# A change to a kernel

A Trainium2 kernel in raw Bass. Each change is traced through the code before it is run; then its result is given, and at the end why.

## The kernel

This version passes the check below.

~~~python
import itertools
from contextlib import ExitStack
import concourse.bass as bass
from concourse import mybir
F32 = mybir.dt.float32
F32R = mybir.dt.float32r
I32 = mybir.dt.int32
ALU = mybir.AluOpType
ACTF = mybir.ActivationFunctionType
AX = mybir.AxisListType
def autoint(nc, X, table, WQ, WK, WV, WR, W1, b1, W2, b2, W3, b3, Wlin, out):
    BATCH, F = X.shape
    VOCAB = table.shape[0] // F
    D = table.shape[1]
    L = WQ.shape[0]
    H = 2
    DH = D // H
    N1, N2 = W1.shape[1], W2.shape[1]
    TB = 128
    TILES = BATCH // TB
    NP = TB // 2
    UP = 8
    C = UP * F
    UL = NP // UP
    NU = L * UL
    TOTAL = TILES * NU
    XC = NP * F
    FC = (F + 1) // 2
    LASTW = (F - 2 * (FC - 1)) * D
    BK = 4
    NB = FC // BK
    ER = 10
    HF = H * F
    FOLDS = (F - 1).bit_length()
    KR = 64 + F
    W = 512
    KC = N1 // 128
    EAT = W - TB
    G = UP
    SR = 256
    YR = HF + D
    VS = 3
    PS = 2
    XS = 5
    EXP_AT, PV_AT, NEW_AT = 1, 2, 3
    LEAD = 2
    STEPS = TOTAL + NEW_AT + 1
    H1T_AT = FC - 1
    L2_PARTS = [range(0, KC // 2)] + [range(c, c + 1) for c in range(KC // 2, KC)]
    L2_AT = H1T_AT + 1
    CONVERT_AHEAD = 2
    CR = 3
    WS = 4
    L2_LAST = L2_AT + len(L2_PARTS) - 1
    SUM_AT = 0
    W3_AT = 2
    NEXT = 17
    FIELDS_AT = [2, 2, 2, 2, 2, 2, 2, 2, 1, 2, 0, 2, 0, 2, 2, 0, 2, 2, 2, 0, 2, 2, 2, 2]
    FIRST_FIELDS_AT = [10] + 9 * [2] + [1, 2, 1, 2, 2, 1, 2]
    SHUFFLE_AT = {8: 0, 10: 1, 12: 2, 15: 3, 19: 4}
    LAG = NU - NEXT
    GATHERED = list(itertools.accumulate(FIELDS_AT[NEXT:] + FIELDS_AT[:NEXT]))
    FIRST_GATHERED = list(itertools.accumulate(FIRST_FIELDS_AT))
    def chunk_steps(gathered, first, start):
        steps = []
        for n in range(FC):
            ready = first + next(i for i, done in enumerate(gathered) if done >= min(2 * n + 2, F)) + 1
            steps.append(max(ready, steps[-1] + 1 if steps else start))
        return steps
    CHUNK_STEPS = chunk_steps(GATHERED, -LAG, -3)
    FIRST_CHUNK_STEPS = chunk_steps(FIRST_GATHERED, 0, 0)
    def chunk_at(s):
        if s in FIRST_CHUNK_STEPS:
            return 1, FIRST_CHUNK_STEPS.index(s)
        for t in (s // NU + 1, s // NU + 2):
            at = s - (t - 1) * NU
            if 1 < t < TILES and at in CHUNK_STEPS:
                return t, CHUNK_STEPS.index(at)
        return None
    def fields_at(s):
        if s < len(FIRST_GATHERED):
            return 1, range(FIRST_GATHERED[s] - FIRST_FIELDS_AT[s], FIRST_GATHERED[s])
        t, i = (s + LAG) // NU + 1, (s + LAG) % NU
        n = FIELDS_AT[s % NU]
        return (t, range(GATHERED[i] - n, GATHERED[i])) if 1 < t < TILES else (t, range(0))
    ctx = ExitStack()
    with ctx:
        def sb(name, shape, dt=F32):
            return ctx.enter_context(nc.sbuf_tensor(name, shape, dt))
        def bank(name):
            return ctx.enter_context(nc.psum_tensor(name, [128, W], F32))
        def sem(name):
            return ctx.enter_context(nc.semaphore(name))
        ident = sb("ident", [128, 128])
        ones_c = sb("ones_c", [128, 1])
        w_hi = sb("w_hi", [128, L, 3 * 128], F32R)
        w_lo = sb("w_lo", [128, L, 3 * 128], F32R)
        w1_hi = sb("w1_hi", [128, FC, N1], F32R)
        w1_lo = sb("w1_lo", [128, FC, N1], F32R)
        w2 = sb("w2", [128, KC, N2])
        b1_b = sb("b1_b", [128, N1])
        b2_b = sb("b2_b", [128, N2])
        w3_b = sb("w3_b", [128, N2])
        b3_b = sb("b3_b", [128, 1])
        wl_in = sb("wl_in", [F, 2, D])
        wl = sb("wl", [128, F])
        idx_in = sb("idx_in", [128, TILES, F], I32)
        f_off = sb("f_off", [128, F], I32)
        idx_t = sb("idx_t", [128, 2, F], I32)
        emb = sb("emb", [128, ER, 2 * D])
        embT = sb("embT", [128, 2, FC, TB])
        c_hi = sb("c_hi", [128, CR, TB], F32R)
        c_lo = sb("c_lo", [128, CR, TB], F32R)
        xs = sb("xs", [128, 2, XC])
        w1_in = xs[:, 1, 0:WS * N1].rearrange("q (s n) -> q s n", n=N1)
        x_hi = sb("x_hi", [128, XS, C], F32R)
        x_lo = sb("x_lo", [128, XS, C], F32R)
        w_all = embT[:, 1].rearrange("q c b -> q (c b)")[:, 0:L * (3 * 128 + D)].rearrange("q (l c) -> q l c", l=L)
        yv = sb("yv", [128, L, UP, YR])
        v_sb = sb("v_sb", [KR, VS, H, G, DH])
        v_x = sb("v_x", [KR, VS, G, DH])
        mx = sb("mx", [KR, G, H])
        sd = sb("sd", [KR, G, H, F])
        pe_sb = sd
        den = sb("den", [KR, G, H])
        rd = sb("rd", [KR, G, H])
        pn = sb("pn", [KR, PS, G, H, 64])
        pt = sb("pt", [KR, G, 2, F])
        red = sb("red", [128, TILES * NP])
        w_in = red[0:D, 0:2 * L * D].rearrange("q (k d) -> q k d", d=D)
        wT = red[0:D, 2 * L * D:4 * L * D].rearrange("q (k d) -> q k d", d=D)
        h1 = sb("h1", [128, N1])
        h1T = sb("h1T", [128, KC, 128])
        h2 = sb("h2", [128, N2])
        h2w = sb("h2w", [128, N2])
        dnn = sb("dnn", [128, TILES])
        att_o = sb("att_o", [128, TILES])
        dnn_o = sb("dnn_o", [128, TILES])
        tot = sb("tot", [128, TILES])
        y_out = sb("y_out", [TILES, 128])
        X0, X1, Ob, Mb = (bank(n) for n in ("X0", "X1", "Ob", "Mb"))
        XB = [X0, X1]
        SV = ctx.enter_context(nc.psum_tensor("SV", [128, 4 * W], F32))
        sv_regions = SV[0:KR, :].rearrange("q (g w) -> q g w", w=SR)
        sv_scores = sv_regions[:, :, 0:HF].rearrange("q g (h f) -> q g h f", f=F)
        sv_values = sv_regions[:, :, HF:HF + D].rearrange("q g (h c) -> q h g c", c=DH)
        ld_w = sem("ld_w")
        ld_i = sem("ld_i")
        ld_d = sem("ld_d")
        pre_pool = sem("pre_pool")
        pre_dve = sem("pre_dve")
        pre_pe = sem("pre_pe")
        weights_ready = sem("weights_ready")
        ld_w1 = [sem(f"ld_w1_{k}") for k in range(WS)]
        w1_hi_ready = sem("w1_hi_ready")
        w1_lo_ready = sem("w1_lo_ready")
        c_hi_ready = sem("c_hi_ready")
        c_lo_ready = sem("c_lo_ready")
        idx_ready = sem("idx_ready")
        idx_copied = sem("idx_copied")
        gathered = [sem(f"gathered{k}") for k in range(2 * ER)]
        first_tr_ps = sem("first_tr_ps")
        first_embT = sem("first_embT")
        tr_ps = sem("tr_ps")
        embT_ready = sem("embT_ready")
        shuffled = sem("shuffled")
        l1_ps = sem("l1_ps")
        h1_ready = sem("h1_ready")
        h1T_ps = sem("h1T_ps")
        h1T_ready = sem("h1T_ready")
        l2_ps = sem("l2_ps")
        h2_ready = sem("h2_ready")
        h2w_ready = sem("h2w_ready")
        lin_mult = sem("lin_mult")
        lin_sum = sem("lin_sum")
        dchain = sem("dchain")
        xh_ready = sem("xh_ready")
        xl_ready = sem("xl_ready")
        y_ps = sem("y_ps")
        y_ready = sem("y_ready")
        sv_ps = sem("sv_ps")
        v_ready = sem("v_ready")
        v_moved = [sem(f"v_moved{k}") for k in range(VS)]
        mx_ready = sem("mx_ready")
        sd_ready = sem("sd_ready")
        e_ready = sem("e_ready")
        den_ready = sem("den_ready")
        rd_ready = sem("rd_ready")
        pn_ready = sem("pn_ready")
        t_ps = sem("t_ps")
        pt_ready = sem("pt_ready")
        o_ps = sem("o_ps")
        x_new = sem("x_new")
        fin_pe = sem("fin_pe")
        fin_dve = sem("fin_dve")
        fin_act = sem("fin_act")
        stored = sem("stored")
        LD_W = 16 * (2 + 2 * L + 2 * L + 2)
        LD_D = 16 * 5
        block = ctx.enter_context(nc.Block())
        def regions(j):
            return slice(j * (G // 2), (j + 1) * (G // 2))
        def landed(eng, t, f):
            at = f % (2 * ER)
            eng.wait_ge(gathered[at], 16 * (t * len(range(at, F, 2 * ER)) + f // (2 * ER) + 1))
        def chunk_count(t, n):
            return (t - 1) * FC + n + 1
        def layer_of(u):
            return (u % NU) // UL
        def tile_step(s):
            return s // NU, s % NU
        def outputs(u):
            return u // NU * (NU - UL) + min(u % NU + 1, NU - UL)
        def last_outputs(u):
            return u // NU * UL + max(u % NU + 1 - (NU - UL), 0)
        def x_buffer(l):
            return min(l, 1)
        def weighted_outputs(u):
            return xs[:, 1, layer_cols(u)].rearrange("q (p f) -> q p f", f=F)
        def converted_at(s):
            t, n = tile_step(s + CONVERT_AHEAD + 1)
            return (t, n) if n < FC and t < TILES else None
        def chunk_embedded(eng, t, n):
            if t > 0:
                eng.wait_ge(embT_ready, chunk_count(t, n))
            else:
                eng.wait_ge(first_embT, n // BK + 1)
        def layer_cols(u):
            return slice((u % UL) * C, (u % UL + 1) * C)
        def x_pair(u, e, p):
            at = (u % UL) * C + p * F
            return xs[64 * e:64 * e + D, x_buffer(layer_of(u)), at:at + F]
        def at_least(eng, semaphore, value):
            if value > 0:
                eng.wait_ge(semaphore, value)
        @block.sync
        def _(sp):
            sp.dma_start(idx_in[:], X.rearrange("(t p) f -> p t f", p=TB)).then_inc(ld_i, 16)
            sp.dma_start(w_in[:, 0:L, :], WQ.rearrange("l d c -> d l c")).then_inc(ld_w, 16)
            sp.dma_start(w_in[:, L:2 * L, :], WK.rearrange("l d c -> d l c")).then_inc(ld_w, 16)
            sp.wait_ge(pre_pool, 1)
            for l in range(L):
                for e in range(2):
                    lo = 64 * e
                    sp.dma_start(w_all[lo:lo + D, l, 256 + lo:256 + lo + D], WR[l]).then_inc(ld_w, 16)
                    sp.dma_start(w_all[lo:lo + D, l, 384:384 + D], WV[l]).then_inc(ld_w, 16)
            for e in range(2):
                sp.dma_start(wl_in[:, e, :], Wlin.rearrange("(f d) o -> f (d o)", f=F)).then_inc(ld_w, 16)
            sp.dma_start(w2[:], W2.rearrange("(c p) n -> p c n", p=128)).then_inc(ld_d, 16)
            sp.dma_start(b1_b[:], b1[None, :].to_broadcast([128, N1])).then_inc(ld_d, 16)
            sp.dma_start(b2_b[:], b2[None, :].to_broadcast([128, N2])).then_inc(ld_d, 16)
            sp.dma_start(w3_b[:], W3.rearrange("n o -> o n").to_broadcast([128, N2])).then_inc(ld_d, 16)
            sp.dma_start(b3_b[:], b3[None, :].to_broadcast([128, 1])).then_inc(ld_d, 16)
            for n in range(FC):
                w = LASTW if n == FC - 1 else 128
                at_least(sp, w1_lo_ready, n - WS + 1)
                sp.dma_start(w1_in[0:w, n % WS, :], W1[n * 128:n * 128 + w, :]).then_inc(ld_w1[n % WS], 16)
            for u in range(TOTAL):
                sp.wait_ge(v_ready, u + 1)
                for b in range(2):
                    lo, hi = 64 * b, 64 * (1 - b)
                    sp.dma_start(v_x[hi:hi + F, u % VS, :, :], v_sb[lo:lo + F, u % VS, 1 - b, :, :]).then_inc(v_moved[u % VS], 16)
            sp.wait_ge(fin_act, 1)
            sp.dma_start(out.rearrange("(t p) o -> t (p o)", p=128), y_out[:]).then_inc(stored, 16)
            sp.wait_ge(stored, 16)
        def shuffle(eng, t, k, e, odd):
            n = BK - 1 if odd and k == NB - 1 else BK
            src = embT[64 * odd:64 * odd + D, t % 2, k * BK:k * BK + n, NP * e:NP * (e + 1)]
            dst = xs[64 * e:64 * e + D, 0, :].rearrange("q (p f) -> q f p", f=F)
            f0 = 2 * BK * k + odd
            return eng.tensor_copy(dst[:, f0:f0 + 2 * (n - 1) + 1:2, :], src)
        @block.gpsimd
        def _(pool):
            nc.gpsimd.memset(w_all, 0.0).then_inc(pre_pool, 1)
            nc.gpsimd.iota(f_off[:], pattern=[[VOCAB, F]], base=0, channel_multiplier=0).then_inc(pre_pool, 1)
            nc.gpsimd.memset(ident[:], 0.0).then_inc(pre_pool, 1)
            pool.wait_ge(pre_pool, 3)
            nc.gpsimd.affine_select(out=ident[:], in_=ident[:], compare_op=ALU.not_equal, fill=1.0, base=0,
                                    pattern=[[-1, 128]], channel_multiplier=1).then_inc(pre_pool, 1)
            nc.gpsimd.memset(pn[:], 0.0).then_inc(pre_pool, 1)
            def gather(t, f):
                n = f // 2
                if f == 0:
                    nc.gpsimd.tensor_copy(idx_t[:, t % 2, :], idx_in[:, t, :]).then_inc(idx_copied, 1)
                    pool.wait_ge(idx_copied, t + 1)
                before = t * FC + n - ER
                if f % 2 == 0 and 0 <= before < FC:
                    pool.wait_ge(first_tr_ps, before // BK + 1)
                elif f % 2 == 0 and before >= FC:
                    pool.wait_ge(tr_ps, before - FC + 1)
                nc.gpsimd.indirect_dma_start(
                    out=emb[:, n % ER, f % 2 * D:(f % 2 + 1) * D], out_offset=None, in_=table,
                    in_offset=bass.IndirectOffsetOnAxis(ap=idx_t[:, t % 2, f:f + 1], axis=0),
                ).then_inc(gathered[f % (2 * ER)], 16)
            def shuffle_for(t, k):
                pool.wait_ge(embT_ready, (t - 1) * FC + BK * (k + 1))
                pool.wait_ge(sv_ps, 2 * ((t - 1) * NU + UL))
                pool.wait_ge(xl_ready, (t - 1) * NU + UL)
                for e in range(2):
                    for odd in range(2):
                        pool.wait_ge(shuffled, t * NB * 4 + k * 4 + e * 2 + odd)
                        shuffle(nc.gpsimd, t, k, e, odd).then_inc(shuffled, 1)
                pool.wait_ge(shuffled, t * NB * 4 + k * 4 + 4)
            pool.wait_ge(idx_ready, 1)
            for f in range(F):
                gather(0, f)
            pool.wait_ge(first_tr_ps, NB)
            for s in range(TOTAL):
                t, ts = tile_step(s)
                at_least(pool, o_ps, s - PV_AT)
                for f in fields_at(s)[1]:
                    gather(fields_at(s)[0], f)
                shuffles = ts in SHUFFLE_AT and t + 1 < TILES
                if shuffles:
                    for back in range(min(4, s + 1)):
                        for f in fields_at(s - back)[1]:
                            landed(pool, fields_at(s - back)[0], f)
                    shuffle_for(t + 1, SHUFFLE_AT[ts])
        @block.tensor
        def _(pe):
            pe.wait_ge(pre_pool, 5)
            pe.wait_ge(ld_w, LD_W)
            for k in range(2 * L):
                nc.tensor.transpose(X0[0:D, k * D:(k + 1) * D], w_in[:, k, :], ident[0:D, 0:D])
            nc.tensor.transpose(X1[0:128, 0:F], wl_in[:].rearrange("f e d -> f (e d)"),
                                ident[0:F, 0:F]).then_inc(pre_pe, 1)
            pe.wait_ge(pre_dve, 1)
            for l in range(L):
                for h in range(H):
                    for e in range(2):
                        last = nc.tensor.matmul([Ob, Mb][h][64 * e:64 * e + D, l * D:(l + 1) * D],
                                                wT[DH * h:DH * (h + 1), L + l, :],
                                                wT[DH * h:DH * (h + 1), l, :], start=True, stop=True)
            last.then_inc(pre_pe, 1)
            pe.wait_ge(weights_ready, 1)
            pe.wait_ge(ld_d, LD_D)
            def first_embedding(k):
                at_least(pe, first_embT, k)
                for c in range(BK):
                    n = k * BK + c
                    w = LASTW if n == FC - 1 else 128
                    for f in range(2 * n, min(2 * n + 2, F)):
                        landed(pe, 0, f)
                    last = nc.tensor.transpose(Mb[0:w, c * 128:(c + 1) * 128], emb[:, n % ER, 0:w], ident[:])
                last.then_inc(first_tr_ps, 1)
            def embedding(t, n, alone):
                w = LASTW if n == FC - 1 else 128
                for f in range(2 * n, min(2 * n + 2, F)):
                    landed(pe, t, f)
                at_least(pe, embT_ready, chunk_count(t, n) - 1)
                nc.tensor.matmul(Ob[0:w, EAT:EAT + TB], emb[:, n % ER, 0:w], ident[:], start=alone, stop=True,
                                 is_transpose=True, skip_group_check=True).then_inc(tr_ps, 1)
            def first_layer(t, n):
                i = t * FC + n
                pe.wait_ge(c_lo_ready, i + 1)
                if n == 0:
                    at_least(pe, h2_ready, t)
                nc.tensor.matmul(Mb[:], c_lo[:, i % CR, :], w1_hi[:, n, :], start=(n == 0), stop=False)
                nc.tensor.matmul(Mb[:], c_hi[:, i % CR, :], w1_lo[:, n, :], start=False, stop=False)
                return nc.tensor.matmul(Mb[:], c_hi[:, i % CR, :], w1_hi[:, n, :], start=False, stop=(n == FC - 1))
            def dense(t, s):
                if s < FC - 1:
                    last = first_layer(t, s + 1)
                    if s == FC - 2:
                        last.then_inc(l1_ps, 1)
                elif s == H1T_AT:
                    pe.wait_ge(h1_ready, t + 1)
                    for c in range(KC):
                        last = nc.tensor.transpose(Mb[:, c * 128:(c + 1) * 128], h1[:, c * 128:(c + 1) * 128], ident[:])
                    last.then_inc(h1T_ps, 1)
                elif s <= L2_LAST:
                    pe.wait_ge(h1T_ready, t + 1)
                    for c in L2_PARTS[s - L2_AT]:
                        last = nc.tensor.matmul(Mb[:, 0:N2], h1T[:, c, :], w2[:, c, :], start=(c == 0), stop=(c == KC - 1))
                    if s == L2_LAST:
                        last.then_inc(l2_ps, 1)
                elif t + 1 < TILES:
                    first_layer(t + 1, 0)
            def product(out_ps, l, at, slot):
                nc.tensor.matmul(out_ps, w_hi[:, l, at:at + 128], x_lo[:, slot, :], start=True, stop=False)
                nc.tensor.matmul(out_ps, w_lo[:, l, at:at + 128], x_hi[:, slot, :], start=False, stop=False)
                return nc.tensor.matmul(out_ps, w_hi[:, l, at:at + 128], x_hi[:, slot, :], start=False, stop=True)
            def transposes(u, j):
                for g in range(G // 2):
                    last = nc.tensor.transpose(XB[j][0:KR, g * 128:g * 128 + KR],
                                               pn[:, u % PS, j * (G // 2) + g, :, :].rearrange("q h f -> q (h f)")[:, 0:KR],
                                               ident[0:KR, 0:KR])
                last.then_inc(t_ps, 1)
            def scores(u):
                l = layer_of(u)
                for j in range(2):
                    if j == 0:
                        at_least(pe, v_ready, u)
                    for pp in range(2):
                        for e, b in ((0, 0), (1, 1), (0, 1), (1, 0)):
                            p = 4 * j + 2 * pp + b
                            at = ((2 * j + e) * 2 + pp) * SR
                            last = nc.tensor.matmul(SV[64 * b:64 * b + F, at:at + YR], x_pair(u, e, p),
                                                    yv[64 * e:64 * e + D, l, p, :],
                                                    start=True, stop=True, skip_group_check=True)
                    last.then_inc(sv_ps, 1)
            def attended(u):
                pe.wait_ge(v_moved[u % VS], 32 * (u // VS + 1))
                for p in range(UP):
                    j, pp, b = p // 4, p % 4 // 2, p % 2
                    if p % 4 == 0:
                        pe.wait_ge(pt_ready, 2 * u + j + 1)
                    for e in range(2):
                        g = (2 * j + e) * 2 + pp
                        for h in range(H):
                            lo, po = 64 * h, 64 * e + DH * h
                            v = v_sb[lo:lo + F, u % VS, h, g, :] if b == h else v_x[lo:lo + F, u % VS, g, :]
                            last = nc.tensor.matmul(Ob[po:po + DH, p * F:(p + 1) * F], v, pt[lo:lo + F, g, b, :],
                                                    start=False, stop=True, skip_group_check=True)
                last.then_inc(o_ps, 1)
            for k in range(NB):
                first_embedding(k)
            pe.wait_ge(first_embT, NB)
            pe.wait_ge(w1_lo_ready, FC)
            first_layer(0, 0)
            for s in range(STEPS):
                t, ts = tile_step(s)
                u = s - PV_AT
                if s < TOTAL:
                    pe.wait_ge(xl_ready, s + 1)
                    for h in range(H):
                        at_least(pe, pt_ready, 2 * (u - 1) + h + 1)
                        product(XB[h][:, 0:C], layer_of(s), h * 128, s % XS).then_inc(y_ps, 1)
                    dense(t, ts)
                if 0 < u <= TOTAL:
                    if layer_of(u - 1) == L - 1:
                        pe.wait_ge(lin_mult, last_outputs(u - 1))
                    else:
                        pe.wait_ge(x_new, outputs(u - 1))
                if 0 <= u < TOTAL:
                    if chunk_at(s - 1):
                        pe.wait_ge(embT_ready, chunk_count(*chunk_at(s - 1)))
                    product(Ob[:, 0:C], layer_of(u), 256, u % XS)
                if chunk_at(s):
                    embedding(*chunk_at(s), u < 0)
                if 0 <= u < TOTAL:
                    pe.wait_ge(pn_ready, u + 1)
                    for j in range(2):
                        pe.wait_ge(y_ready, min(2 * s + j + 1, 2 * TOTAL))
                        transposes(u, j)
                if s < TOTAL:
                    pe.wait_ge(y_ready, 2 * s + 2)
                    scores(s)
                if 0 <= u < TOTAL:
                    attended(u)
            pe.wait_ge(lin_sum, TILES * UL)
            for t in range(TILES):
                for e in range(2):
                    lo = 64 * e
                    last = nc.tensor.matmul(X0[lo:lo + NP, t:t + 1], red[lo:lo + D, t * NP:(t + 1) * NP],
                                            ones_c[lo:lo + D, :], start=True, stop=True)
            last.then_inc(fin_pe, 1)
            pe.wait_ge(fin_dve, 2)
            nc.tensor.transpose(X1[0:TILES, 0:128], tot[:], ident[:]).then_inc(fin_pe, 1)
        @block.scalar
        def _(act):
            def first_embedding(k):
                act.wait_ge(first_tr_ps, k + 1)
                n = BK - 1 if k == NB - 1 else BK
                last = nc.scalar.copy(embT[:, 0, k * BK:k * BK + n, :].rearrange("q c b -> q (c b)"), Mb[:, 0:n * 128])
                if n < BK:
                    last = nc.scalar.copy(embT[0:LASTW, 0, k * BK + n, :], Mb[0:LASTW, n * 128:])
                last.then_inc(first_embT, 1)
            def evacuate_embedding(t, n):
                w = LASTW if n == FC - 1 else 128
                act.wait_ge(tr_ps, chunk_count(t, n))
                nc.scalar.copy(embT[0:w, t % 2, n, :], Ob[0:w, EAT:EAT + TB]).then_inc(embT_ready, 1)
            def split_high(u):
                if u % NU < UL:
                    act.wait_ge(shuffled, (u // NU + 1) * NB * 4)
                else:
                    act.wait_ge(x_new, outputs(u - UL))
                at_least(act, o_ps, u - XS + 1)
                nc.scalar.copy(x_hi[:, u % XS, :], xs[:, x_buffer(layer_of(u)), layer_cols(u)]).then_inc(xh_ready, 1)
            def convert_high(t, n):
                i = t * FC + n
                w = LASTW if n == FC - 1 else 128
                chunk_embedded(act, t, n)
                if i >= CR:
                    at_least(act, o_ps, (i - CR) // FC * NU + (i - CR) % FC - PV_AT)
                    act.wait_ge(c_lo_ready, i - CR + 1)
                nc.scalar.copy(c_hi[0:w, i % CR, :], embT[0:w, t % 2, n, :]).then_inc(c_hi_ready, 1)
            act.wait_ge(weights_ready, 1)
            for k in range(NB):
                for n in range(k * BK, (k + 1) * BK):
                    w = LASTW if n == FC - 1 else 128
                    act.wait_ge(ld_w1[n % WS], 16 * (n // WS + 1))
                    nc.scalar.copy(w1_hi[0:w, n, :], w1_in[0:w, n % WS, :]).then_inc(w1_hi_ready, 1)
                first_embedding(k)
                if k == 0:
                    for n in range(CONVERT_AHEAD + 1):
                        convert_high(0, n)
            for u in range(LEAD):
                split_high(u)
            for s in range(STEPS):
                t, ts = tile_step(s)
                u = s - NEW_AT
                if 0 <= u < TOTAL and layer_of(u) < L - 1:
                    act.wait_ge(o_ps, u + 1)
                    if layer_of(u) == 0:
                        at_least(act, lin_sum, (u // NU - 1) * UL + u % UL + 1)
                    nc.scalar.activation(xs[:, 1, layer_cols(u)], Ob[:, 0:C], ACTF.Relu).then_inc(x_new, 1)
                if chunk_at(s - 1):
                    at_least(act, o_ps, s - PV_AT)
                    evacuate_embedding(*chunk_at(s - 1))
                if s + LEAD < TOTAL:
                    split_high(s + LEAD)
                if s < TOTAL:
                    at_least(act, sv_ps, 2 * s)
                    for h in range(H):
                        act.wait_ge(y_ps, 2 * s + h + 1)
                        nc.scalar.copy(yv[:, layer_of(s), :, h * F:(h + 1) * F],
                                       XB[h][:, 0:C].rearrange("q (p f) -> q p f", f=F)).then_inc(y_ready, 1)
                u = s - EXP_AT
                if 0 <= u < TOTAL:
                    at_least(act, pn_ready, u)
                    act.wait_ge(sd_ready, 2 * u + 2)
                    nc.scalar.activation(pe_sb[:], sd[:], ACTF.Exp).then_inc(e_ready, 1)
                    at_least(act, o_ps, u - VS + 1)
                    nc.scalar.copy(v_sb[:, u % VS, :, :, :], sv_values).then_inc(v_ready, 1)
                if s < TOTAL and ts == H1T_AT:
                    act.wait_ge(h1T_ps, t + 1)
                    nc.scalar.activation(h1T[:].rearrange("q k b -> q (k b)"), Mb[:], ACTF.Relu).then_inc(h1T_ready, 1)
                u = s - PV_AT
                if 0 <= u < TOTAL:
                    at_least(act, o_ps, u)
                    for j in range(2):
                        act.wait_ge(t_ps, 2 * u + j + 1)
                        nc.scalar.copy(pt[:, j * (G // 2):(j + 1) * (G // 2), :, :].rearrange("q g b f -> q (g b) f"),
                                       XB[j][0:KR, :].rearrange("q (n f) -> q n f", f=64)[:, :, 0:F]).then_inc(pt_ready, 1)
                if converted_at(s):
                    convert_high(*converted_at(s))
            act.wait_ge(fin_pe, 2)
            nc.scalar.activation(y_out[:], X1[0:TILES, 0:128], ACTF.Sigmoid).then_inc(fin_act, 1)
        @block.vector
        def _(dve):
            nc.vector.memset(SV[:], 0.0)
            nc.vector.memset(ones_c[:], 1.0)
            nc.vector.memset(w1_hi[LASTW:, FC - 1, :].bitcast(F32), 0.0)
            nc.vector.memset(w1_lo[LASTW:, FC - 1, :].bitcast(F32), 0.0)
            dve.wait_ge(ld_i, 16)
            dve.wait_ge(pre_pool, 2)
            nc.vector.tensor_tensor(idx_in[:], idx_in[:],
                                    f_off[:, None, :].to_broadcast([128, TILES, F]), ALU.add).then_inc(idx_ready, 1)
            dve.wait_ge(pre_pe, 1)
            nc.vector.tensor_copy(wl[:], X1[:, 0:F])
            nc.vector.tensor_copy(red[0:D, 2 * L * D:4 * L * D], X0[0:D, 0:2 * L * D]).then_inc(pre_dve, 1)
            for l in range(L):
                nc.vector.tensor_copy(yv[:, l, :, HF:YR], w_all[:, l:l + 1, 384:384 + D].to_broadcast([128, UP, D]))
            dve.wait_ge(pre_pe, 2)
            for e in range(2):
                lo = 64 * e
                for h in range(H):
                    last = nc.vector.tensor_copy(
                        w_all[lo:lo + D, :, h * 128 + lo:h * 128 + lo + D],
                        [Ob, Mb][h][lo:lo + D, 0:L * D].rearrange("q (l d) -> q l d", l=L))
            last.then_inc(dchain, 1)
            dve.wait_ge(dchain, 1)
            nc.vector.tensor_copy(w_hi[:], w_all[:, :, 0:384]).then_inc(dchain, 1)
            dve.wait_ge(dchain, 2)
            nc.vector.tensor_tensor(w_lo[:], w_all[:, :, 0:384], w_hi[:], ALU.subtract).then_inc(weights_ready, 1)
            dve.wait_ge(ld_d, LD_D)
            def split_low(u):
                dve.wait_ge(xh_ready, u + 1)
                nc.vector.tensor_tensor(x_lo[:, u % XS, :], xs[:, x_buffer(layer_of(u)), layer_cols(u)], x_hi[:, u % XS, :],
                                        ALU.subtract).then_inc(xl_ready, 1)
            def convert_low(t, n):
                i = t * FC + n
                w = LASTW if n == FC - 1 else 128
                dve.wait_ge(c_hi_ready, i + 1)
                nc.vector.tensor_tensor(c_lo[0:w, i % CR, :], embT[0:w, t % 2, n, :], c_hi[0:w, i % CR, :],
                                        ALU.subtract).then_inc(c_lo_ready, 1)
            for k in range(NB):
                for n in range(k * BK, (k + 1) * BK):
                    w = LASTW if n == FC - 1 else 128
                    dve.wait_ge(w1_hi_ready, n + 1)
                    nc.vector.tensor_tensor(w1_lo[0:w, n, :], w1_in[0:w, n % WS, :], w1_hi[0:w, n, :],
                                            ALU.subtract).then_inc(w1_lo_ready, 1)
                dve.wait_ge(first_embT, k + 1)
                if k == 0:
                    for n in range(CONVERT_AHEAD + 1):
                        convert_low(0, n)
                for e in range(2):
                    for odd in range(2):
                        shuffle(nc.vector, 0, k, e, odd).then_inc(shuffled, 1)
            for u in range(LEAD):
                split_low(u)
            def weighted(u):
                dve.wait_ge(o_ps, u + 1)
                if chunk_at(u + PV_AT):
                    dve.wait_ge(embT_ready, chunk_count(*chunk_at(u + PV_AT)))
                nc.vector.scalar_tensor_tensor(out=weighted_outputs(u),
                                               in0=Ob[:, 0:C].rearrange("q (p f) -> q p f", f=F), scalar=0.0,
                                               in1=wl[:, None, :].to_broadcast([128, UP, F]),
                                               op0=ALU.max, op1=ALU.mult).then_inc(lin_mult, 1)
            def summed(u):
                dve.wait_ge(lin_mult, last_outputs(u))
                at = u // NU * NP + u % UL * UP
                nc.vector.tensor_reduce(red[:, at:at + UP], weighted_outputs(u),
                                        AX.X, ALU.add).then_inc(lin_sum, 1)
            def dense_output(t):
                dve.wait_ge(h2_ready, t + 1)
                nc.vector.scalar_tensor_tensor(out=h2w[:], in0=h2[:], scalar=0.0, in1=w3_b[:],
                                               op0=ALU.max, op1=ALU.mult).then_inc(h2w_ready, 1)
                dve.wait_ge(h2w_ready, t + 1)
                nc.vector.tensor_reduce(dnn[:, t:t + 1], h2w[:], AX.X, ALU.add)
            for s in range(TOTAL):
                t, ts = tile_step(s)
                for j in range(2):
                    dve.wait_ge(sv_ps, 2 * s + j + 1)
                    nc.vector.tensor_reduce(mx[:, regions(j), :], sv_scores[:, regions(j)], AX.X, ALU.max).then_inc(mx_ready, 1)
                at_least(dve, e_ready, s)
                for j in range(2):
                    gs = regions(j)
                    dve.wait_ge(mx_ready, 2 * s + j + 1)
                    nc.vector.tensor_tensor(sd[:, gs], sv_scores[:, gs],
                                            mx[:, gs, :, None].to_broadcast([KR, G // 2, H, F]),
                                            ALU.subtract).then_inc(sd_ready, 1)
                u = s - PV_AT
                if u >= 0 and layer_of(u) == L - 1:
                    weighted(u)
                if s + LEAD < TOTAL:
                    split_low(s + LEAD)
                if converted_at(s):
                    convert_low(*converted_at(s))
                if t > 0 and 0 <= ts - SUM_AT < UL:
                    summed(t * NU - UL + ts - SUM_AT)
                if u >= TOTAL - UL:
                    summed(u)
                dve.wait_ge(e_ready, s + 1)
                nc.vector.tensor_reduce(den[:], pe_sb[:], AX.X, ALU.add).then_inc(den_ready, 1)
                dve.wait_ge(den_ready, s + 1)
                nc.vector.reciprocal(rd[:], den[:]).then_inc(rd_ready, 1)
                dve.wait_ge(rd_ready, s + 1)
                at_least(dve, t_ps, 2 * (s - PS + 1))
                nc.vector.tensor_tensor(pn[:, s % PS, :, :, 0:F], pe_sb[:], rd[:, :, :, None].to_broadcast([KR, G, H, F]),
                                        ALU.mult).then_inc(pn_ready, 1)
                if ts == H1T_AT - 2:
                    dve.wait_ge(l1_ps, t + 1)
                    nc.vector.tensor_tensor(h1[:], Mb[:], b1_b[:], ALU.add).then_inc(h1_ready, 1)
                if ts == L2_LAST - 1:
                    dve.wait_ge(l2_ps, t + 1)
                    nc.vector.tensor_tensor(h2[:], Mb[:, 0:N2], b2_b[:], ALU.add).then_inc(h2_ready, 1)
                if ts == W3_AT and t > 0:
                    dense_output(t - 1)
            dense_output(TILES - 1)
            for u in range(TOTAL - PV_AT, TOTAL):
                weighted(u)
                summed(u)
            dve.wait_ge(fin_pe, 1)
            nc.vector.tensor_scalar(att_o[:], X0[:, 0:TILES], 0.0, None, ALU.max)
            nc.vector.tensor_scalar(dnn_o[:], dnn[:], b3_b[:, 0:1], 0.0, ALU.add, ALU.max).then_inc(fin_dve, 1)
            dve.wait_ge(fin_dve, 1)
            nc.vector.tensor_tensor(tot[:], att_o[:], dnn_o[:], ALU.add).then_inc(fin_dve, 1)
_INS = ["r_X", "L0_rec_emb_table", "L0_rec_WQ", "L0_rec_WK", "L0_rec_WV", "L0_rec_WR", "L0_rec_W1", "L0_rec_b1",
        "L0_rec_W2", "L0_rec_b2", "L0_rec_W3", "L0_rec_b3", "L0_rec_Wlin"]
def kernel(**inputs):
    import numpy as np
    import concourse.bacc as bacc
    from concourse.bass_utils import run_bass_kernel_spmd
    nc = bacc.Bacc("TRN2", target_bir_lowering=False, num_devices=1)
    arrays, args = {}, []
    for name in _INS:
        a = np.ascontiguousarray(inputs[name])
        arrays[name] = a
        args.append(nc.dram_tensor(name, a.shape, mybir.dt.from_np(a.dtype), kind="ExternalInput").ap())
    out = nc.dram_tensor("y", (inputs["r_X"].shape[0], 1), F32, kind="ExternalOutput").ap()
    autoint(nc, *args, out)
    r = run_bass_kernel_spmd(nc, [arrays], core_ids=[0])
    return r.results[0]["y"]
~~~

## The check

Each version is built for the chip and then run in the instruction-level simulator with its race detector on. The run must end, and the outputs must be finite and agree with the reference within bounds. A version can fail by a data race, a semaphore race, a deadlock, NaN or inf, wrong values, a read of memory that it has not written, or a refusal by the build. The simulator fills memory that was never written with NaN and refuses most reads of bytes that still belong to an earlier tile.

## Change 1, to the kernel above

~~~diff
--- before.py
+++ after.py
@@ -33,6 +33,7 @@
     HF = H * F
     FOLDS = (F - 1).bit_length()
     KR = 64 + F
+    KT = KR + KR % 2
     W = 512
     KC = N1 // 128
     EAT = W - TB
@@ -52,8 +53,9 @@
     CR = 3
     WS = 4
     L2_LAST = L2_AT + len(L2_PARTS) - 1
+    FLOAT32_AT = range(H1T_AT, L2_LAST + 1)
     SUM_AT = 0
-    W3_AT = 2
+    W3_AT = UL + 1
     NEXT = 17
     FIELDS_AT = [2, 2, 2, 2, 2, 2, 2, 2, 1, 2, 0, 2, 0, 2, 2, 0, 2, 2, 2, 0, 2, 2, 2, 2]
     FIRST_FIELDS_AT = [10] + 9 * [2] + [1, 2, 1, 2, 2, 1, 2]
@@ -124,7 +126,7 @@
         pe_sb = sd
         den = sb("den", [KR, G, H])
         rd = sb("rd", [KR, G, H])
-        pn = sb("pn", [KR, PS, G, H, 64])
+        pn = sb("pn", [KT, PS, G, H, 64])
         pt = sb("pt", [KR, G, 2, F])
         red = sb("red", [128, TILES * NP])
         w_in = red[0:D, 0:2 * L * D].rearrange("q (k d) -> q k d", d=D)
@@ -174,6 +176,7 @@
         lin_mult = sem("lin_mult")
         lin_sum = sem("lin_sum")
         dchain = sem("dchain")
+        sv_cleared = sem("sv_cleared")
         xh_ready = sem("xh_ready")
         xl_ready = sem("xl_ready")
         y_ps = sem("y_ps")
@@ -190,6 +193,7 @@
         t_ps = sem("t_ps")
         pt_ready = sem("pt_ready")
         o_ps = sem("o_ps")
+        o_half = sem("o_half")
         x_new = sem("x_new")
         fin_pe = sem("fin_pe")
         fin_dve = sem("fin_dve")
@@ -251,6 +255,7 @@
             sp.dma_start(b2_b[:], b2[None, :].to_broadcast([128, N2])).then_inc(ld_d, 16)
             sp.dma_start(w3_b[:], W3.rearrange("n o -> o n").to_broadcast([128, N2])).then_inc(ld_d, 16)
             sp.dma_start(b3_b[:], b3[None, :].to_broadcast([128, 1])).then_inc(ld_d, 16)
+            sp.wait_ge(weights_ready, 1)
             for n in range(FC):
                 w = LASTW if n == FC - 1 else 128
                 at_least(sp, w1_lo_ready, n - WS + 1)
@@ -307,7 +312,7 @@
             pool.wait_ge(first_tr_ps, NB)
             for s in range(TOTAL):
                 t, ts = tile_step(s)
-                at_least(pool, o_ps, s - PV_AT)
+                at_least(pool, o_half, s - PV_AT)
                 for f in fields_at(s)[1]:
                     gather(fields_at(s)[0], f)
                 shuffles = ts in SHUFFLE_AT and t + 1 < TILES
@@ -328,12 +333,10 @@
             for l in range(L):
                 for h in range(H):
                     for e in range(2):
-                        last = nc.tensor.matmul([Ob, Mb][h][64 * e:64 * e + D, l * D:(l + 1) * D],
+                        last = nc.tensor.matmul(SV[64 * e:64 * e + D, h * W + l * D:h * W + (l + 1) * D],
                                                 wT[DH * h:DH * (h + 1), L + l, :],
                                                 wT[DH * h:DH * (h + 1), l, :], start=True, stop=True)
             last.then_inc(pre_pe, 1)
-            pe.wait_ge(weights_ready, 1)
-            pe.wait_ge(ld_d, LD_D)
             def first_embedding(k):
                 at_least(pe, first_embT, k)
                 for c in range(BK):
@@ -382,9 +385,9 @@
                 return nc.tensor.matmul(out_ps, w_hi[:, l, at:at + 128], x_hi[:, slot, :], start=False, stop=True)
             def transposes(u, j):
                 for g in range(G // 2):
-                    last = nc.tensor.transpose(XB[j][0:KR, g * 128:g * 128 + KR],
-                                               pn[:, u % PS, j * (G // 2) + g, :, :].rearrange("q h f -> q (h f)")[:, 0:KR],
-                                               ident[0:KR, 0:KR])
+                    last = nc.tensor.transpose(XB[j][0:KT, g * 128:g * 128 + KT],
+                                               pn[:, u % PS, j * (G // 2) + g, :, :].rearrange("q h f -> q (h f)")[:, 0:KT],
+                                               ident[0:KT, 0:KT])
                 last.then_inc(t_ps, 1)
             def scores(u):
                 l = layer_of(u)
@@ -412,12 +415,17 @@
                             v = v_sb[lo:lo + F, u % VS, h, g, :] if b == h else v_x[lo:lo + F, u % VS, g, :]
                             last = nc.tensor.matmul(Ob[po:po + DH, p * F:(p + 1) * F], v, pt[lo:lo + F, g, b, :],
                                                     start=False, stop=True, skip_group_check=True)
+                    if p == UP // 2 - 1:
+                        last.then_inc(o_half, 1)
                 last.then_inc(o_ps, 1)
             for k in range(NB):
                 first_embedding(k)
             pe.wait_ge(first_embT, NB)
             pe.wait_ge(w1_lo_ready, FC)
             first_layer(0, 0)
+            pe.wait_ge(weights_ready, 1)
+            pe.wait_ge(sv_cleared, 1)
+            pe.wait_ge(ld_d, LD_D)
             for s in range(STEPS):
                 t, ts = tile_step(s)
                 u = s - PV_AT
@@ -426,7 +434,8 @@
                     for h in range(H):
                         at_least(pe, pt_ready, 2 * (u - 1) + h + 1)
                         product(XB[h][:, 0:C], layer_of(s), h * 128, s % XS).then_inc(y_ps, 1)
-                    dense(t, ts)
+                    if ts not in FLOAT32_AT:
+                        dense(t, ts)
                 if 0 < u <= TOTAL:
                     if layer_of(u - 1) == L - 1:
                         pe.wait_ge(lin_mult, last_outputs(u - 1))
@@ -436,6 +445,8 @@
                     if chunk_at(s - 1):
                         pe.wait_ge(embT_ready, chunk_count(*chunk_at(s - 1)))
                     product(Ob[:, 0:C], layer_of(u), 256, u % XS)
+                if s < TOTAL and ts in FLOAT32_AT:
+                    dense(t, ts)
                 if chunk_at(s):
                     embedding(*chunk_at(s), u < 0)
                 if 0 <= u < TOTAL:
@@ -485,13 +496,12 @@
                     at_least(act, o_ps, (i - CR) // FC * NU + (i - CR) % FC - PV_AT)
                     act.wait_ge(c_lo_ready, i - CR + 1)
                 nc.scalar.copy(c_hi[0:w, i % CR, :], embT[0:w, t % 2, n, :]).then_inc(c_hi_ready, 1)
-            act.wait_ge(weights_ready, 1)
             for k in range(NB):
+                first_embedding(k)
                 for n in range(k * BK, (k + 1) * BK):
                     w = LASTW if n == FC - 1 else 128
                     act.wait_ge(ld_w1[n % WS], 16 * (n // WS + 1))
                     nc.scalar.copy(w1_hi[0:w, n, :], w1_in[0:w, n % WS, :]).then_inc(w1_hi_ready, 1)
-                first_embedding(k)
                 if k == 0:
                     for n in range(CONVERT_AHEAD + 1):
                         convert_high(0, n)
@@ -505,9 +515,6 @@
                     if layer_of(u) == 0:
                         at_least(act, lin_sum, (u // NU - 1) * UL + u % UL + 1)
                     nc.scalar.activation(xs[:, 1, layer_cols(u)], Ob[:, 0:C], ACTF.Relu).then_inc(x_new, 1)
-                if chunk_at(s - 1):
-                    at_least(act, o_ps, s - PV_AT)
-                    evacuate_embedding(*chunk_at(s - 1))
                 if s + LEAD < TOTAL:
                     split_high(s + LEAD)
                 if s < TOTAL:
@@ -533,13 +540,14 @@
                         act.wait_ge(t_ps, 2 * u + j + 1)
                         nc.scalar.copy(pt[:, j * (G // 2):(j + 1) * (G // 2), :, :].rearrange("q g b f -> q (g b) f"),
                                        XB[j][0:KR, :].rearrange("q (n f) -> q n f", f=64)[:, :, 0:F]).then_inc(pt_ready, 1)
+                if chunk_at(s):
+                    evacuate_embedding(*chunk_at(s))
                 if converted_at(s):
                     convert_high(*converted_at(s))
             act.wait_ge(fin_pe, 2)
             nc.scalar.activation(y_out[:], X1[0:TILES, 0:128], ACTF.Sigmoid).then_inc(fin_act, 1)
         @block.vector
         def _(dve):
-            nc.vector.memset(SV[:], 0.0)
             nc.vector.memset(ones_c[:], 1.0)
             nc.vector.memset(w1_hi[LASTW:, FC - 1, :].bitcast(F32), 0.0)
             nc.vector.memset(w1_lo[LASTW:, FC - 1, :].bitcast(F32), 0.0)
@@ -558,9 +566,10 @@
                 for h in range(H):
                     last = nc.vector.tensor_copy(
                         w_all[lo:lo + D, :, h * 128 + lo:h * 128 + lo + D],
-                        [Ob, Mb][h][lo:lo + D, 0:L * D].rearrange("q (l d) -> q l d", l=L))
+                        SV[lo:lo + D, h * W:h * W + L * D].rearrange("q (l d) -> q l d", l=L))
             last.then_inc(dchain, 1)
             dve.wait_ge(dchain, 1)
+            nc.vector.memset(SV[:], 0.0).then_inc(sv_cleared, 1)
             nc.vector.tensor_copy(w_hi[:], w_all[:, :, 0:384]).then_inc(dchain, 1)
             dve.wait_ge(dchain, 2)
             nc.vector.tensor_tensor(w_lo[:], w_all[:, :, 0:384], w_hi[:], ALU.subtract).then_inc(weights_ready, 1)
@@ -614,6 +623,9 @@
                 for j in range(2):
                     dve.wait_ge(sv_ps, 2 * s + j + 1)
                     nc.vector.tensor_reduce(mx[:, regions(j), :], sv_scores[:, regions(j)], AX.X, ALU.max).then_inc(mx_ready, 1)
+                u = s - PV_AT
+                if u >= 0 and layer_of(u) == L - 1:
+                    weighted(u)
                 at_least(dve, e_ready, s)
                 for j in range(2):
                     gs = regions(j)
@@ -621,9 +633,6 @@
                     nc.vector.tensor_tensor(sd[:, gs], sv_scores[:, gs],
                                             mx[:, gs, :, None].to_broadcast([KR, G // 2, H, F]),
                                             ALU.subtract).then_inc(sd_ready, 1)
-                u = s - PV_AT
-                if u >= 0 and layer_of(u) == L - 1:
-                    weighted(u)
                 if s + LEAD < TOTAL:
                     split_low(s + LEAD)
                 if converted_at(s):
@@ -638,7 +647,7 @@
                 nc.vector.reciprocal(rd[:], den[:]).then_inc(rd_ready, 1)
                 dve.wait_ge(rd_ready, s + 1)
                 at_least(dve, t_ps, 2 * (s - PS + 1))
-                nc.vector.tensor_tensor(pn[:, s % PS, :, :, 0:F], pe_sb[:], rd[:, :, :, None].to_broadcast([KR, G, H, F]),
+                nc.vector.tensor_tensor(pn[0:KR, s % PS, :, :, 0:F], pe_sb[:], rd[:, :, :, None].to_broadcast([KR, G, H, F]),
                                         ALU.mult).then_inc(pn_ready, 1)
                 if ts == H1T_AT - 2:
                     dve.wait_ge(l1_ps, t + 1)
~~~

### Trace

1. Hunks in order.
- `KT`: new row count. `FLOAT32_AT` new; `W3_AT` becomes `UL + 1`.
- `pn` grows to KT partitions.
- New semaphores `sv_cleared`, `o_half`.
- SP waits `weights_ready` before the W1 loads into `w1_in`.
- Pool paces on `o_half` instead of `o_ps`.
- PE prologue products go to `SV` banks 0 and 1 instead of `Ob`/`Mb`; PE waits on `weights_ready`, `ld_d` move down.
- `transposes` use KT.
- `attended` increments `o_half` after p = 3.
- PE waits `weights_ready`, `sv_cleared`, `ld_d` after `first_layer(0, 0)`.
- `dense` moves behind the `Ob` product for `ts in FLOAT32_AT`.
- ACT loses `weights_ready`; `first_embedding(k)` precedes the W1 copies.
- ACT `evacuate_embedding` moves to the end of step s, for `chunk_at(s)`; its `o_ps` wait is removed.
- DVE: `SV` memset moves after `dchain` 1; copies read `SV`; `weighted` moves up; `pn[0:KR]` is written.

2. Numbers. `FIELDS_AT` has 24 entries summing to 39: F = 39, NU = 24, UL = 8, L = 3, D = 64, FC = 20, NB = 5, KR = 103, KT = 104, C = 312, EAT = 384. `Mb[:]` is 512 wide, so KC = 4, H1T_AT = 19, L2_LAST = 22, `FLOAT32_AT` = 19..22, W3_AT = 9.

3. `SV` in the prologue. Head h writes columns h·512 to h·512+191, so row tiles 0 and 32 land in banks 0 and 1. DVE reads them after `pre_pe` 2. The memset follows `dve.wait_ge(dchain, 1)`, set by the last of those copies on the FIFO vector queue. `scores(0)` follows `pe.wait_ge(sv_cleared, 1)`. Meanwhile PE writes only `Mb`, another bank.

4. Removed `weights_ready` waits. Does anything now overwrite `w_all` = `embT[:, 1]` early? ACT's `first_embedding` writes `embT[:, 0]` only. The first write of `embT[:, 1]` waits `tr_ps`, raised in PE step 1, after the relocated wait. `Mb` no longer holds weights. `first_layer(0, 0)` reads no `ld_d` tensor; `w2` is read at step 20. Cycle test: ACT block k needs `first_tr_ps` k+1, which needs `first_embT` k and gathers that wait `first_tr_ps` at most 3. W1 load n needs `w1_lo_ready` n−3, from DVE block k−1, which needs only `first_embT` k−1 beforehand. `weights_ready` depends on `pre_pe` 2 alone. Every chain points backwards.

5. KT. Pool's `memset(pn[:], 0.0)` covers row 103; column 103 of the (h f) view is h = 1, f = 39, also zero. The output `XB[j][0:104, g*128:g*128+104]` ends at column 488 for g = 3, inside the bank. ACT reads rows 0..102, columns 0..38 of each 64, all written. `ident[0:104, 0:104]` exists.

6. `o_half`. It counts one per `attended`, on a different matmul from `o_ps`; Pool's largest wait is TOTAL−3. Did the old `o_ps` wait guard data? `gather` guards its `emb` slot and its `gathered` semaphore with `first_tr_ps` or `tr_ps`, for chunk n−10. `idx_t[:, t % 2]` is rewritten after the previous tile's `tr_ps` waits, which cover tile t−2's gathers. `shuffle_for` waits `embT_ready`, `sv_ps`, `xl_ready` itself. The wait only paces.

7. The moved evacuation. `FIRST_GATHERED` starts at 10, so chunks 0..4 are ready at step 1 and `FIRST_CHUNK_STEPS` starts 1, 2, 3.
- s = 1, u = −1: PE transposes chunk (1,0) into `Ob[0:128, 384:512]`; no `attended`. ACT copies it; PE step 2 waits `embT_ready` 1 before `product(Ob[:, 0:C], ...)`. Ordered.
- s = 2, u = 0: PE writes chunk (1,1), `tr_ps` = 2, then `transposes(0, j)`, `scores(2)`, `attended(0)`. `attended` waits `v_moved[0]` 32, `pt_ready` 1, and `pt_ready` 2 at p = 4. It writes `Ob[po:po + DH, p * F:(p + 1) * F]` with po = 0, 32, 64, 96, all four quadrants.
- ACT step 2: `at_least(act, o_ps, 0)` emits nothing; the two `pt` copies raise `pt_ready` to 2; the next instruction is `nc.scalar.copy(embT[0:w, t % 2, n, :], Ob[0:w, EAT:EAT + TB])` behind `tr_ps` 2 only.
Does anything order that read against the matmuls of `attended(0)`? `attended` has no `embT_ready` wait; the earlier `embT_ready` waits of step 2 ask for 1, chunk (1,0). ACT has lost `at_least(act, o_ps, s - PV_AT)`, which in the old position at step 3 asked for `o_ps` 1, the end of `attended(0)`. In general ACT now knows `o_ps` ≥ u, and `attended(u)` raises it to u+1. The increment `pt_ready` 2 releases matmuls p = 4..7 and is directly followed by the ACT read, so the two can overlap.
The columns are disjoint (0..311 against 384..511), but `Ob` is `[128, 512]` fp32, one 2 KiB bank. The Trainium skill, "PSUM — Partial Sum Buffer", states that two engines on one bank and quadrant collide even at disjoint columns, raising an error, and that guards go by bank, not address. This is an unordered TensorE write and ScalarE read of one bank.
- It repeats on every chunk step with u ≥ 0, for example s = 10 (u = 8), through the last tile's chunks.

8. Other users of `Ob`. `weighted(u)` waits `o_ps` u+1 and `embT_ready` of `chunk_at(u + PV_AT)`, so DVE reads after ACT. The next step's product waits the same count. The Relu is on ACT behind `o_ps` u+1.

9. `weighted` moved up. DVE step 18 waits `o_ps` 17, from `attended(16)` in PE step 18. That needs `pt_ready` 34 from ACT step 18, which follows Exp(17) on `sd_ready` 36 from DVE step 17. `embT_ready` comes at the end of the same ACT step. Nothing needs DVE step 18's subtraction. `u` is still set before `summed(u)`. Its write to `xs[:, 1]` follows `o_ps` u+1, later than `scores(u)` and `xl_ready` u+1.

10. `dense` moved. Step 19: `h1_ready` comes from DVE step 17 on `l1_ps` from PE step 18; the preceding `lin_mult` wait needs `weighted(16)` in DVE step 18, traced in step 9. ACT step 19 waits `h1T_ps`, raised before PE waits `y_ready`. Step 22: PE waits `lin_mult` for `weighted(19)`, issued in DVE step 21 ahead of `dve.wait_ge(l2_ps, t + 1)`. Had the order been reversed it would hang; it is not. Step 23's `first_layer(t + 1, 0)` still waits `h2_ready`.

11. W3_AT = 9. `dense_output(t - 1)` reads `h2` at ts 9; the next write is at ts 21, after the `h2w_ready` wait. One call per tile keeps the counts at t+1.

12. Weighing. No build refusal, hang, or unwritten read was found. One fault stands: step 7, ACT's read of `Ob[0:128, 384:512]` against the writes of `attended(0)` into the same bank, first at step 2, unordered on every schedule. The bytes do not overlap, so the values would be right if bank conflicts went unreported; that is the remaining route to a pass. The forecast is a PSUM bank conflict reported as a data race.

Verdict before the run: it fails with a data race (chance of passing: 24 in 100).

### Result

The version failed with a data race.

~~~text
PsumBankConflict: PSUM bank conflict (core 0): PE WRITE(Ob) and the earlier Activation READ(Ob) both use PSUM bank 2, partitions 0-31, and nothing orders them: the earlier instruction is Activation instruction #50 and engine PE is only synchronized with Activation instructions through #48.
Prior Instruction I-37929 : ACT TensorCopy wait:S[tr_ps]>=2 out=[dt.float32@embT_set+2688:[[5120, 128], [1, 128]]] in=[dt.float32@Ob_set+384:[[512, 128], [1, 128]]]  update:S[embT_ready]++1
Current Instruction I-5373 :  PE Matmult wait:S[pt_ready]>=1 out=[dt.float32@Ob_set:[[512, 32], [1, 39]]] in=[dt.float32@pt_set:[[624, 39], [1, 39]], dt.float32@v_sb_set:[[1536, 39], [1, 32]]] start_tensor_calc=False stop_tensor_calc=True tile_size=(64, 32) tile_position=(0, 0) 
~~~

## Trying a fix

Step 7 found it. The message names `attended(0)`'s first matmul, waiting `pt_ready` 1, against ACT's `Ob` read behind `tr_ps` 2, instruction #50, with PE synchronized only through #48. PE must wait for that chunk's `embT_ready` before `attended(u)`.

~~~diff
--- before.py
+++ after.py
@@ -459,4 +459,6 @@
                     scores(s)
                 if 0 <= u < TOTAL:
+                    if chunk_at(s):
+                        pe.wait_ge(embT_ready, chunk_count(*chunk_at(s)))
                     attended(u)
             pe.wait_ge(lin_sum, TILES * UL)
~~~

ACT's copy now completes before any `attended` write to `Ob`, on every chunk step. The new risk is a deadlock: ACT reaches the copy after the second `pt` copy, whose `t_ps` PE raised earlier, and after waits for `o_ps` at most u, `v_ready`'s scores and `sd_ready` 2s from DVE step s - 1. None needs `attended(u)`. A later fault hidden by this early stop at step 2 remains possible. Chance of passing: 87 in 100.

The patched version passed the check.

The run confirms that PE's wait for chunk (t, n) orders ACT's read of `Ob` before `attended(u)`, and that nothing deadlocks; the patched version was not run on a chip. The patch cures the fault and keeps all of the change. It gives up the overlap of that copy with `attended(u)`. The older `embT_ready` wait before the next `Ob` product is now redundant, except in step 2, since step 1 has no `attended`. The "must" above is too strict: by the code, a wait on ACT for `o_ps` u + 1 ahead of the copy would also order the two (not run).

## Why change 1 failed

The rule that decides the case is in the Trainium skill, "PSUM — Partial Sum Buffer": a TensorE write and a ScalarE read of one bank and quadrant must be ordered even at disjoint columns.

Before the change, `at_least(act, o_ps, s - PV_AT)` ahead of the evacuation, one step later, held the copy until the `attended` of the chunk's own step had finished.

On a chip. By that page it would raise `PSUM_COLLISION` when the two accesses overlap, and the reader mostly gets wrong data (not run).

The trace in hindsight. Step 7 decided it. It stressed matmuls p = 4..7; the message names p = 0, which is equally unordered.

Step 4, "needs only `first_embT` k−1 beforehand", is false. That DVE block also waits `w1_hi_ready`, whose copies now follow ACT's `first_embedding(k-1)`, so it needs `first_embT` k. No cycle results.

Step 12, "the values would be right if bank conflicts went unreported", is false for a chip, where colliding reads mostly return wrong data.

Step 2 inferred unprinted shapes; the message bears out F = 39, DH = 32 and FC = 20. The passing patched version shows that no second fault was hidden behind the first in this check.

To carry over. When a PSUM evacuation is moved or loses a wait, list every access by another engine, matmul writes above all, that can touch the same bank and quadrant while it runs, disjoint columns included. For each, find the semaphore that puts it before or after the copy.
